# A change to a kernel

A Trainium2 kernel in Tile for eight cores. Each change is traced through the code before it is run; then its result is given, and at the end why.

## The inputs

From the reference program:

~~~python
kernel_name = 'mk_prb_d1_jaxref_r4_b132f3'
~~~

The reference program's inputs, by name, type and shape, before any split over the cores:

~~~text
L0_attn_x: bfloat16 [4, 2048, 256]
L0_attn_Wq: bfloat16 [256, 1024]
L0_attn_bq: bfloat16 [1024]
L0_attn_Wk: bfloat16 [256, 1024]
L0_attn_bk: bfloat16 [1024]
L0_attn_Wv: bfloat16 [256, 1024]
L0_attn_bv: bfloat16 [1024]
L0_attn_Wo: bfloat16 [1024, 256]
L0_attn_bo: bfloat16 [256]
L0_ffn_Wq: bfloat16 [256, 256]
L0_ffn_routers: bfloat16 [255, 256]
L0_ffn_leaf_keys: bfloat16 [256, 256]
L0_ffn_leaf_values: bfloat16 [256, 256]
L0_ffn_Wout_w: bfloat16 [256, 256]
L0_ffn_Wout_b: bfloat16 [256]
~~~

## The kernel

This version passes the check below.

~~~python
import concourse.bass as bass
import concourse.tile as tile
from concourse import mybir
from concourse.libnrt import get_dma_mask_from_physical, logical_to_physical_core_id
BF = mybir.dt.bfloat16
F32 = mybir.dt.float32
ACTF = mybir.ActivationFunctionType
ALU = mybir.AluOpType
EPS_LN = 1e-5
EPS_DEN = 1e-6
E1 = 2.718281828459045
NCH = 8
NARM = 128
GROUPS = [(0, 2), (2, 4), (4, 5), (5, 6), (6, 7), (7, 8)]
def input_shard_spec():
    return {"L0_attn_x": (("core_a", "core_b"), "hbm", None)}
def _peer(arm, rank):
    base = arm.logical - arm.logical % 8
    phys = logical_to_physical_core_id(base + rank, arm.node_id_4)
    return phys % 8, arm.pa.rid, get_dma_mask_from_physical(int(arm) % 128, phys)
def kernel(tc, ins, outs):
    nc = tc.nc
    x = ins["L0_attn_x"]
    out = outs[0]
    outv = out.rearrange("b (h c p) f -> (b h) p c f", h=2, c=NCH, p=128)
    row = lambda b: b.rearrange("(o n) -> o n", o=1)
    with (
        tc.sbuf_pool(name="sb", bufs=1) as sb,
        tc.sbuf_pool(name="wk", bufs=3) as wk,
        tc.manual_schedule(),
    ):
        X = sb.tile([128, NCH, 256], BF, name="X")
        xv = x.rearrange("b (c p) f -> p (b c) f", p=128)
        W = {n: sb.tile([128, 2, 1024], BF, name="W" + n) for n in "kvq"}
        R = {n: sb.tile([128, 1024], BF, name="R" + n) for n in "kv"}
        R["q"] = R["k"]
        brow = {n: sb.tile([1, 1024], BF, name="brow" + n) for n in "kv"}
        brow["q"] = brow["k"]
        Wo = sb.tile([128, 8, 256], BF, name="Wo")
        FWq = sb.tile([128, 2, 256], BF, name="FWq")
        RT_n = sb.tile([128, 2, 256], BF, name="RT_n")
        LV = sb.tile([128, 2, 256], BF, name="LV")
        WO2 = sb.tile([128, 2, 256], BF, name="WO2")
        b1 = sb.tile([128, 256], BF, name="b1")
        b2 = sb.tile([128, 256], BF, name="b2")
        ident = sb.tile([128, 128], BF, name="ident")
        mask = sb.tile([128, 2, 4, 128], BF, name="mask")
        neg1 = sb.tile([128, 1], F32, name="neg1")
        epsln = sb.tile([128, 1], F32, name="epsln")
        junk = sb.tile([128, 1], F32, name="junk")
        Rst = sb.tile([128, 8, 65], BF, name="Rst")
        XN = sb.tile([128, NCH, 256], BF, name="XN")
        Vx = sb.tile([128, NCH, 16, 65], BF, name="Vx")
        nc.sync.dma_start(out=X[:, 0:2, :], in_=xv[:, 0:2, :])
        nc.scalar.dma_start(out=X[:, 2:4, :], in_=xv[:, 2:4, :])
        nc.sync.dma_start(out=X[:, 4:6, :], in_=xv[:, 4:6, :])
        nc.scalar.dma_start(out=X[:, 6:8, :], in_=xv[:, 6:8, :])
        nc.vector.memset(neg1[:], -1.0)
        nc.vector.memset(epsln[:], EPS_LN / (E1 * E1))
        nc.vector.memset(XN[:, :, 0:1], 1.0)
        nc.vector.memset(RT_n[:, 1, :], 0.0)
        nc.scalar.activation(out=junk[:], in_=epsln[:], func=ACTF.Sqrt, bias=epsln[:])
        nc.gpsimd.memset(ident[:], 1.0)
        nc.gpsimd.affine_select(out=ident[:], in_=ident[:], pattern=[[1, 128]], compare_op=ALU.is_equal,
                                fill=0.0, base=0, channel_multiplier=-1)
        kv = lambda w: w.rearrange("(k p) n -> p k n", p=128)
        def load_w(n, eng):
            w, b = ins["L0_attn_W" + n], ins["L0_attn_b" + n]
            eng.dma_start(out=W[n][:], in_=kv(w))
            eng.dma_start(out=R[n][:], in_=w[0:1, :].to_broadcast([128, 1024]))
            eng.dma_start(out=brow[n][:], in_=row(b))
        wkd = ins["L0_attn_Wk"]
        for h in range(2):
            hs = slice(h * 512, (h + 1) * 512)
            nc.sync.dma_start(out=W["k"][:, :, hs], in_=kv(wkd)[:, :, hs])
            nc.sync.dma_start(out=R["k"][:, hs], in_=wkd[0:1, hs].to_broadcast([128, 512]))
            if h == 0:
                nc.sync.dma_start(out=brow["k"][:], in_=row(ins["L0_attn_bk"]))
        rt = ins["L0_ffn_routers"]
        nc.gpsimd.dma_start(out=RT_n[:, 0, :], in_=rt[0:128, :])
        nc.gpsimd.dma_start(out=RT_n[0:127, 1, :], in_=rt[128:255, :])
        nc.gpsimd.dma_start(out=LV[:], in_=kv(ins["L0_ffn_leaf_values"]))
        nc.gpsimd.dma_start(out=WO2[:], in_=kv(ins["L0_ffn_Wout_w"]))
        nc.gpsimd.dma_start(out=FWq[:], in_=kv(ins["L0_ffn_Wq"]))
        nc.gpsimd.memset(Rst[:], 0.0)
        nc.gpsimd.memset(Vx[:, :, :, 64:65], 1.0)
        load_w("v", nc.sync)
        nc.sync.dma_start(out=b1[:], in_=row(ins["L0_attn_bo"]).to_broadcast([128, 256]))
        nc.sync.dma_start(out=b2[:], in_=row(ins["L0_ffn_Wout_b"]).to_broadcast([128, 256]))
        nc.sync.dma_start(out=Wo[:], in_=ins["L0_attn_Wo"].rearrange("(t p) n -> p t n", p=128))
        land = [sb.tile([128, 8, b - a, 256], BF, name=f"land{g}") for g, (a, b) in enumerate(GROUPS)]
        with tc.collective(replica_groups=[list(range(8))],
                           shared_outs=[Rst[:]] + [l[:] for l in land], sems=1 + len(GROUPS)) as cc:
            p8_cm = tc.psum_pool(name="p8", bufs=4)
            p8 = p8_cm.__enter__()
            tick = [0]
            def bank(shape, dt, name, tag=None):
                if tag is None:
                    tag = "an"[tick[0] % 2]
                    tick[0] += 1
                return p8.tile(shape, dt, name=name, tag=tag)
            xnT = sb.tile([128, 2, 1024], BF, name="xnT")
            st6 = sb.tile([128, NCH, 6], F32, name="st6")
            mv = sb.tile([128, NCH, 2], F32, name="mv")
            rs = sb.tile([128, NCH], F32, name="rs")
            def warm(n):
                pw = bank([128, 512], F32, "warm")
                for i in range(n):
                    nc.tensor.matmul(pw[:, 0:128], lhsT=ident[:], rhs=ident[:], start=True, stop=True)
            def ln_a(h):
                cr = range(4 * h, 4 * h + 4)
                for c in cr:
                    nc.vector.bn_stats(out=st6[:, c, :], in_=X[:, c, :])
                    if c % 4:
                        nc.vector.bn_aggr(out=mv[:, c - 1, :], in_=st6[:, c - 1, :])
                nc.vector.bn_aggr(out=mv[:, 4 * h + 3, :], in_=st6[:, 4 * h + 3, :])
                nc.scalar.activation(out=rs[:, 4 * h:4 * h + 4], in_=mv[:, 4 * h:4 * h + 4, 1], func=ACTF.Sqrt,
                                     bias=epsln[:], scale=1.0 / (E1 * E1))
            def ln_b(h):
                h0 = 4 * h
                nc.vector.reciprocal(rs[:, h0:h0 + 4], rs[:, h0:h0 + 4])
                for c in range(h0, h0 + 4):
                    nc.vector.tensor_scalar(out=XN[:, c, 1:256], in0=X[:, c, 1:256], scalar1=mv[:, c, 0:1],
                                            scalar2=rs[:, c:c + 1], op0=ALU.subtract, op1=ALU.mult)
            def ln_c(q):
                ptx = bank([128, 2, 2, 128], BF, "ptx")
                for ci in range(2):
                    for k in range(2):
                        nc.tensor.transpose(ptx[:, k, ci, :], XN[:, 2 * q + ci, k * 128:(k + 1) * 128], ident[:])
                dst = xnT[:, :, q * 256:(q + 1) * 256]
                src = ptx[:].rearrange("p k c t -> p k (c t)")
                if q >= 2:
                    nc.vector.tensor_copy(dst, src)
                else:
                    nc.scalar.copy(dst, src)
                if q == 1:
                    nc.scalar.activation(out=junk[:], in_=neg1[:], func=ACTF.Exp, bias=neg1[:])
            ff = {}
            G = sb.tile([128, 2, 256], BF, name="G")
            P = sb.tile([128, 2, 256], BF, name="P")
            def transpose_w(src):
                p = bank([128, 2, 2, 128], BF, "pw")
                for k in range(2):
                    for m in range(2):
                        nc.tensor.transpose(p[:, k, m, :], src[:, m, k * 128:(k + 1) * 128], ident[:])
                return p
            def evac_w(p, name):
                d = sb.tile([128, 2, 256], BF, name=name)
                nc.scalar.copy(d[:], p[:].rearrange("p k m n -> p k (m n)"))
                return d
            def prep_w(n, eng, h0=0, h1=1024):
                w = h1 - h0
                eng.tensor_tensor(out=W[n][:, :, h0:h1], in0=W[n][:, :, h0:h1],
                                  in1=R[n][:, h0:h1].unsqueeze(1).to_broadcast([128, 2, w]), op=ALU.subtract)
                eng.tensor_scalar(
                    out=W[n][0:1, 0, h0:h1], in0=brow[n][:, h0:h1], scalar1=0.0 if n == "v" else 1.0, scalar2=E1,
                    op0=ALU.add, op1=ALU.mult)
            fq = sb.tile([128, 2, 256], BF, name="fq")
            f0 = sb.tile([128, 2], F32, name="f0")
            warm(36)
            wtr = [transpose_w(RT_n), transpose_w(LV)]
            warm(8)
            ln_a(0)
            ln_a(1)
            ln_b(0)
            ln_b(1)
            for q in range(4):
                ln_c(q)
                if q == 1:
                    wtr.append(transpose_w(WO2))
            prep_w("k", nc.gpsimd, 0, 256)
            prep_w("k", nc.gpsimd, 256, 512)
            prep_w("k", nc.gpsimd, 512, 1024)
            load_w("q", nc.sync)
            nc.vector.tensor_copy(f0[:], FWq[:, :, 0])
            for k in range(2):
                nc.vector.tensor_scalar(out=fq[:, k, :], in0=FWq[:, k, :], scalar1=f0[:, k:k + 1], scalar2=None,
                                        op0=ALU.subtract)
            prep_w("v", nc.gpsimd)
            prep_w("q", nc.gpsimd)
            bs = sb.tile([128, 256], F32, name="bs")
            nc.gpsimd.tensor_tensor(out=bs[:], in0=b1[:], in1=b2[:], op=ALU.add)
            nc.gpsimd.tensor_scalar_mul(bs[:], bs[:], 1.0 / 128)
            nc.gpsimd.memset(mask[:], 1.0)
            nc.gpsimd.affine_select(out=mask[:], in_=mask[:], pattern=[[0, 2], [0, 4], [1, 128]], compare_op=ALU.is_ge,
                                    fill=0.0, base=0, channel_multiplier=-1)
            cs = lambda c: slice(c * 128, (c + 1) * 128)
            KT = sb.tile([128, 8, 1024], BF, name="KT")
            QT = sb.tile([128, 8, 1024], BF, name="QT")
            def proj(w, dst, t):
                for half in range(2):
                    hs = slice(half * 512, (half + 1) * 512)
                    ps = bank([128, 512], F32, "psj")
                    for k in range(2):
                        nc.tensor.matmul(ps[:], lhsT=w[:, k, t * 128:(t + 1) * 128], rhs=xnT[:, k, hs],
                                         start=(k == 0), stop=(k == 1))
                    e = wk.tile([128, 512], BF, name="e")
                    nc.scalar.activation(out=e[:], in_=ps[:], func=ACTF.Exp, scale=1.0 / E1)
                    nc.vector.scalar_tensor_tensor(out=dst[:, t, hs], in0=e[:], scalar=E1, in1=ps[:],
                                                   op0=ALU.min, op1=ALU.max)
            def ffn_g2():
                pg = bank([128, 2, 256], F32, "pg")
                for cb in range(2):
                    for k in range(2):
                        nc.tensor.matmul(pg[:, cb, :], lhsT=fq[:, k, cb * 128:(cb + 1) * 128], rhs=ff["rtT"][:, k, :],
                                         start=(k == 0), stop=(k == 1))
                nc.vector.tensor_copy(G[:], pg[:])
            lvs = sb.tile([128, 2, 2, 128], BF, name="lvs")
            def ffn_p1():
                pair = ff["lvT"][:].rearrange("p k (n two) -> p k n two", two=2)
                nc.gpsimd.tensor_tensor(out=lvs[:, :, 0, :], in0=pair[:, :, :, 1], in1=pair[:, :, :, 0], op=ALU.add)
                nc.gpsimd.tensor_tensor(out=lvs[:, :, 1, :], in0=pair[:, :, :, 1], in1=pair[:, :, :, 0], op=ALU.subtract)
            def ffn_p2():
                pp = bank([128, 2, 256], F32, "pp")
                for mb in range(2):
                    for k in range(2):
                        nc.tensor.matmul(pp[:, mb, :], lhsT=lvs[:, k, mb, :], rhs=ff["woT"][:, k, :],
                                         start=(k == 0), stop=(k == 1))
                nc.vector.scalar_tensor_tensor(out=P[:, 0, :], in0=pp[:, 0, :], scalar=1.0 / 256, in1=bs[:],
                                               op0=ALU.mult, op1=ALU.add)
                nc.vector.tensor_scalar_mul(P[:, 1, :], pp[:, 1, :], 1.0 / 256)
            T = sb.tile([128, NCH, 128], F32, name="T")
            t7T = sb.tile([128, 1024], BF, name="t7T")
            def gates(h):
                pz = bank([128, 4, 128], F32, "pz")
                for ci in range(4):
                    c = 4 * h + ci
                    for k in range(2):
                        nc.tensor.matmul(pz[:, ci, 0:127], lhsT=xnT[:, k, cs(c)], rhs=G[:, k, 0:127],
                                         start=(k == 0), stop=(k == 1))
                nc.scalar.activation(out=T[:, 4 * h:4 * h + 4, 0:127], in_=pz[:, :, 0:127], func=ACTF.Tanh,
                                     scale=0.5 / E1)
            def gates7(h):
                hs = slice(h * 512, (h + 1) * 512)
                pz = bank([128, 512], F32, "pz7")
                for k in range(2):
                    nc.tensor.matmul(pz[:], lhsT=G[:, k, 127:255], rhs=xnT[:, k, hs], start=(k == 0), stop=(k == 1))
                nc.scalar.activation(out=t7T[:, hs], in_=pz[:], func=ACTF.Tanh, scale=0.5 / E1)
            lp = [sb.tile([128, NCH, 1 << l], BF, name=f"lp{l}") for l in range(8)]
            nc.gpsimd.memset(lp[0][:], 1.0)
            tm = sb.tile([128, NCH, 64], F32, name="tm")
            def tree(l):
                n = 1 << l
                nv = lp[l + 1][:].rearrange("p c (n two) -> p c n two", two=2)
                tl = T[:, :, n - 1:2 * n - 1]
                m = tm[:, :, 0:n]
                nc.gpsimd.tensor_tensor(out=m, in0=tl, in1=lp[l][:], op=ALU.mult)
                nc.gpsimd.tensor_tensor(out=nv[:, :, :, 1], in0=lp[l][:], in1=m, op=ALU.add)
                nc.gpsimd.tensor_tensor(out=nv[:, :, :, 0], in0=lp[l][:], in1=m, op=ALU.subtract)
            lpT = sb.tile([128, 2, 1024], BF, name="lpT")
            def lptr(h):
                hs = slice(h * 512, (h + 1) * 512)
                pl = bank([128, 4, 128], BF, "pl")
                for ci in range(4):
                    nc.tensor.transpose(pl[:, ci, :], lp[7][:, 4 * h + ci, :], ident[:])
                nc.scalar.copy(lpT[:, 0, hs], pl[:].rearrange("p c t -> p (c t)"))
                nc.gpsimd.tensor_tensor(out=lpT[:, 1, hs], in0=t7T[:, hs], in1=lpT[:, 0, hs], op=ALU.mult)
            Sb = sb.tile([128, NCH, 8, 65], BF, name="Sb")
            Sf = [sb.tile([128, 8, 65], F32, name=f"Sf{i}") for i in range(5)]
            KTOK = {}
            def ktr(c):
                ptk = bank([128, 8, 128], BF, "ptk")
                for t in range(8):
                    nc.tensor.transpose(ptk[:, t, :], KT[:, t, cs(c)], ident[:])
                kt = wk.tile([128, 8, 128], BF, name="kt")
                if c in (0, 7):
                    nc.vector.tensor_copy(kt[:], ptk[:])
                else:
                    nc.scalar.copy(kt[:], ptk[:])
                KTOK[c] = kt
            def vproj(c):
                for half in range(2):
                    ps = bank([128, 512], F32, "psv")
                    for k in range(2):
                        nc.tensor.matmul(ps[:], lhsT=xnT[:, k, cs(c)], rhs=W["v"][:, k, half * 512:(half + 1) * 512],
                                         start=(k == 0), stop=(k == 1))
                    vsrc, vdst = ps[:].rearrange("p (h e) -> p h e", e=64), Vx[:, c, 8 * half:8 * half + 8, 0:64]
                    if c in (2, 4, 6):
                        nc.vector.tensor_scalar_mul(vdst, vsrc, 1.0 / E1)
                    else:
                        nc.scalar.mul(vdst, vsrc, 1.0 / E1)
            def state(c):
                kt = KTOK.pop(c)
                for a in range(2):
                    asl = slice(4 * a, 4 * a + 4)
                    ps = bank([128, 4, 65], F32, "pst")
                    for p in range(4):
                        t = 4 * a + p
                        for par in range(2):
                            nc.tensor.matmul(ps[par * 64:(par + 1) * 64, p, :],
                                             lhsT=kt[:, t, par * 64:(par + 1) * 64],
                                             rhs=Vx[:, c, 2 * t + par, :], start=True, stop=True)
                    cur = Sf[c % 5][:, asl] if c < NCH - 1 else Sb[:, c, asl]
                    if c == 0:
                        nc.vector.tensor_copy(cur, ps[:])
                    else:
                        nc.vector.tensor_tensor(out=cur, in0=ps[:], in1=Sf[(c - 1) % 5][:, asl], op=ALU.add)
                if c < NCH - 2:
                    nc.gpsimd.tensor_copy(Sb[:, c, :, :], Sf[c % 5][:])
            def kp(t):
                proj(W["k"], KT, t)
                if t < 3:
                    n_ = ("rtT", "lvT", "woT")[t]
                    ff[n_] = evac_w(wtr[t], n_)
                if t == 4:
                    ffn_g2()
            def tr(*ls):
                for l in ls:
                    tree(l)
            def st2(c):
                state(c)
                state(c + 1)
            def gt(h):
                gates(h)
                gates7(h)
            Q = lambda t: proj(W["q"], QT, t)
            for t in range(7):
                kp(t)
            V, T_ = vproj, ktr
            SP = sb.tile([128, NCH, 8, 65], BF, name="SP")
            def mk_sp(c):
                if c:
                    (nc.vector if c < 3 else nc.gpsimd).tensor_tensor(out=SP[:, c], in0=Sb[:, c - 1], in1=Rst[:], op=ALU.add)
            UL = [(0, 0), (1, 0), (0, 1), (1, 1)] + [(c, g) for c in range(2, NCH) for g in range(2)]
            F = sb.tile([128, NCH, 256], BF, name="F")
            AM, ON, OT, PF = {}, {}, {}, {}
            def scores(u):
                c, g = UL[u]
                pa = [bank([128, 4, 128], F32, "pa", "a") for _ in range(2)]
                for p in range(4):
                    t = 4 * g + p
                    for par in range(2):
                        rows = slice(par * 64, par * 64 + 64)
                        nc.tensor.matmul(pa[par][:, p, :], lhsT=KT[rows, t, cs(c)], rhs=QT[rows, t, cs(c)],
                                         start=True, stop=True)
                am = wk.tile([128, 2, 4, 128], BF, name="am", bufs=4)
                dv = u == 1 or (3 < u < 14 and u % 2 == 0)
                if dv:
                    nc.vector.tensor_tensor(out=am[:, 0], in0=pa[0][:], in1=mask[:, 0], op=ALU.mult)
                for par in range(1 if dv else 0, 2):
                    nc.scalar.copy(am[:, par], pa[par][:])
                    nc.gpsimd.affine_select(out=am[:, par], in_=am[:, par], pattern=[[0, 4], [1, 128]],
                                            compare_op=ALU.is_ge, fill=0.0, base=0, channel_multiplier=-1)
                AM[u] = am
            V(0); kp(7); V(1); V(2); T_(0); gt(0); Q(0); gt(1); ffn_p1(); tr(0, 1, 2, 3, 4, 5, 6); Q(1)
            T_(1); Q(2); st2(0); ffn_p2(); Q(3); T_(2); V(3); Q(4); T_(3); V(4); st2(2); T_(4); V(5); T_(5); Q(5); lptr(0); st2(4); Q(6); lptr(1)
            V(6); T_(6); V(7); T_(7); scores(0); st2(6)
            for arm in tc.SwitchCoreId([mybir.EngineType.Pool], n=NARM):
                r = arm.logical % 8
                if r % 2 == 0:
                    pid, rid, m = _peer(arm, r + 1)
                    cc.remote_dma(Rst[:], Sb[:, NCH - 1, :, :], remote_sem=cc.sems[0], pid=pid,
                                  routing_id=rid, dma_engine_mask=m)
                else:
                    src = logical_to_physical_core_id(arm.logical - 1, arm.node_id_4)
                    m = get_dma_mask_from_physical(src, int(arm) % 128)
                    cc.wait_inc(cc.sems[0], bin(m).count("1"), acquire=[Rst[:]])
            def inter(u, v=None):
                c, g = UL[u]
                first = v is None
                if first:
                    v = [bank([128, 4, 65], F32, "pn", "n") for _ in range(2)]
                for p in range(4):
                    t = 4 * g + p
                    for par in range(2):
                        rows = slice(par * 64, par * 64 + 64)
                        nc.tensor.matmul(v[par][:, p, :], lhsT=QT[rows, t, cs(c)],
                                         rhs=(SP[rows, c, t, :] if c else Rst[rows, t, :]),
                                         start=first and p == 0, stop=not first and p == 3)
                return v
            def intra(u, v=None):
                c, g = UL[u]
                am = AM.pop(u)
                first = v is None
                if first:
                    v = [bank([128, 4, 65], F32, "pn", "n") for _ in range(2)]
                for par in range(2):
                    for p in range(4):
                        t = 4 * g + p
                        nc.tensor.matmul(v[par][:, p, :], lhsT=am[:, par, p, :], rhs=Vx[:, c, 2 * t + par, :],
                                         start=first and p == 0, stop=not first and p == 3)
                return v
            def norm(us, vs):
                rden = wk.tile([128, 2, 2, 4], F32, name="rden")
                n = len(us)
                for i, (u, v) in enumerate(zip(us, vs)):
                    c, g = UL[u]
                    if g == 0:
                        ON[c] = wk.tile([128, 16, 64], BF, name="On")
                    for par in range(2):
                        nc.vector.tensor_scalar_add(rden[:, i, par], v[par][:, :, 64], EPS_DEN * E1 * E1)
                nc.vector.reciprocal(rden[:, 0:n], rden[:, 0:n])
                for i, (u, v) in enumerate(zip(us, vs)):
                    c, g = UL[u]
                    onv = ON[c][:, 8 * g:8 * g + 8, :].rearrange("p (b a) e -> p a b e", a=2)
                    for par in range(2):
                        nc.vector.tensor_tensor(out=onv[:, par], in0=v[par][:, :, 0:64],
                                                in1=rden[:, i, par].unsqueeze(2).to_broadcast([128, 4, 64]), op=ALU.mult)
            def otr(u):
                c, g = UL[u]
                po = bank([128, 4, 128], BF, "po", "a")
                Of = ON[c][:].rearrange("p (t a) e -> p t (a e)", a=2)
                for p in range(4):
                    nc.tensor.transpose(po[:, p, :], Of[:, 4 * g + p, :], ident[:])
                ot = wk.tile([128, 4, 128], BF, name="ot", bufs=5)
                if u % 2 == 0 or u == 2 * NCH - 1:
                    nc.vector.tensor_copy(ot[:], po[:])
                else:
                    nc.scalar.copy(ot[:], po[:])
                OT[(c, g)] = ot
            def outproj(c, last=False):
                pf = bank([128, 256], F32, "pf", "a")
                for k in range(2):
                    nc.tensor.matmul(pf[:], lhsT=lpT[:, k, cs(c)], rhs=P[:, k, :], start=(k == 0), stop=False)
                for g in range(2):
                    if last and g == 0:
                        otr(NU - 1)
                    ot = OT.pop((c, g))
                    for p in range(4):
                        nc.tensor.matmul(pf[:], lhsT=ot[:, p, :], rhs=Wo[:, 4 * g + p, :], start=False,
                                         stop=(g == 1 and p == 3))
                nc.vector.tensor_tensor(out=F[:, c, :], in0=pf[:], in1=X[:, c, :], op=ALU.add)
                send(c)
            def send(c):
                for g, (a, b) in enumerate(GROUPS):
                    if b != c + 1:
                        continue
                    for arm in tc.SwitchCoreId([mybir.EngineType.Pool, mybir.EngineType.SP], n=NARM):
                        r = arm.logical % 8
                        if r:
                            pid, rid, m = _peer(arm, 0)
                            cc.remote_dma(land[g][:, r, :, :], F[:, a:b, :], remote_sem=cc.sems[1 + g],
                                          pid=pid, routing_id=rid, dma_engine_mask=m)
                        else:
                            tot = 0
                            for s in range(1, 8):
                                sp = logical_to_physical_core_id(arm.logical + s, arm.node_id_4)
                                tot += bin(get_dma_mask_from_physical(sp, int(arm) % 128)).count("1")
                            nc.sync.dma_start(out=outv[0, :, a:b, :], in_=F[:, a:b, :])
                            cc.wait_inc(cc.sems[1 + g], tot, acquire=[land[g][:]])
                            for d in range(a, b):
                                nc.sync.dma_start(out=outv[1:8, :, d, :].rearrange("s p f -> p s f"),
                                                  in_=land[g][:, 1:8, d - a, :])
            nc.gpsimd.tensor_copy(Sb[:, NCH - 2, :, :], Sf[(NCH - 2) % 5][:])
            Q(7)
            NU = 2 * NCH
            scores(1)
            mk_sp(1)
            v0 = intra(0)
            scores(2)
            inter(0, v0)
            norm([0], [v0])
            v1 = intra(1)
            inter(1, v1)
            norm([1], [v1])
            scores(3)
            mk_sp(2)
            scores(4)
            va = inter(2)
            otr(0)
            intra(2, va)
            norm([2], [va])
            vb = inter(3)
            scores(5)
            otr(1)
            intra(3, vb)
            norm([3], [vb])
            for k in range(2, NCH):
                ua, ub = 2 * k, 2 * k + 1
                if ub + 1 < NU:
                    scores(ub + 1)
                va = inter(ua)
                vb = inter(ub)
                if k + 1 < NCH:
                    mk_sp(k + 1)
                if ub + 2 < NU:
                    scores(ub + 2)
                otr(ua - 2)
                intra(ua, va)
                if k == NCH - 1:
                    norm([ua], [va])
                intra(ub, vb)
                if k == NCH - 1:
                    norm([ub], [vb])
                else:
                    norm([ua, ub], [va, vb])
                otr(ub - 2)
                if k == 2:
                    outproj(0)
                outproj(k - 1)
            otr(NU - 2)
            outproj(NCH - 1, last=True)
            p8_cm.__exit__(None, None, None)
~~~

## The check

Each version is built for the chip and then run in the instruction-level simulator with its race detector on. The run must end, and the outputs must be finite and agree with the reference within bounds. A version can fail by a data race, a semaphore race, a deadlock, NaN or inf, wrong values, a read of memory that it has not written, or a refusal by the build. The simulator fills memory that was never written with NaN and refuses most reads of bytes that still belong to an earlier tile. Tile gives a tile its slot at its first write; tiles of one tag take their slots in the order in which the code first writes them, while other ready work may be reordered; a deadlock over slots is found when the kernel is built.

## Change 1, to the kernel above

~~~diff
--- before.py
+++ after.py
@@ -91,14 +91,15 @@
         land = [sb.tile([128, 8, b - a, 256], BF, name=f"land{g}") for g, (a, b) in enumerate(GROUPS)]
         with tc.collective(replica_groups=[list(range(8))],
                            shared_outs=[Rst[:]] + [l[:] for l in land], sems=1 + len(GROUPS)) as cc:
-            p8_cm = tc.psum_pool(name="p8", bufs=4)
+            p8_cm = tc.psum_pool(name="p8", bufs=1)
             p8 = p8_cm.__enter__()
-            tick = [0]
-            def bank(shape, dt, name, tag=None):
-                if tag is None:
-                    tag = "an"[tick[0] % 2]
-                    tick[0] += 1
-                return p8.tile(shape, dt, name=name, tag=tag)
+            turn = {None: 0, "w": 0, "a": 0, "n": 0}
+            base = {None: (0, 5), "w": (5, 3), "a": (0, 4), "n": (4, 4)}
+            def bank(shape, dt, name, grp=None):
+                lo, n = base[grp]
+                i = lo + turn[grp] % n
+                turn[grp] += 1
+                return p8.tile(shape, dt, name=name, tag=f"b{i}")
             xnT = sb.tile([128, 2, 1024], BF, name="xnT")
             st6 = sb.tile([128, NCH, 6], F32, name="st6")
             mv = sb.tile([128, NCH, 2], F32, name="mv")
@@ -139,7 +140,7 @@
             G = sb.tile([128, 2, 256], BF, name="G")
             P = sb.tile([128, 2, 256], BF, name="P")
             def transpose_w(src):
-                p = bank([128, 2, 2, 128], BF, "pw")
+                p = bank([128, 2, 2, 128], BF, "pw", "w")
                 for k in range(2):
                     for m in range(2):
                         nc.tensor.transpose(p[:, k, m, :], src[:, m, k * 128:(k + 1) * 128], ident[:])
@@ -314,7 +315,10 @@
                 gates(h)
                 gates7(h)
             Q = lambda t: proj(W["q"], QT, t)
-            for t in range(7):
+            for t in range(3):
+                kp(t)
+            base[None], turn[None] = (0, 8), 5
+            for t in range(3, 7):
                 kp(t)
             V, T_ = vproj, ktr
             SP = sb.tile([128, NCH, 8, 65], BF, name="SP")
~~~

### Trace

1. The diff, hunk by hunk.
 - Pool `p8` goes from `bufs=4` with tags "a" and "n" to `bufs=1` with tags `b0`..`b7`.
 - `bank` now picks its tag from `base[grp]` and `turn[grp]`. Groups: default `(0, 5)`, "w" `(5, 3)`, "a" `(0, 4)`, "n" `(4, 4)`.
 - `transpose_w` asks for group "w".
 - The kp loop is split 3 + 4. Between the parts, `base[None], turn[None] = (0, 8), 5`.
 - No semaphore, SBUF tile, shape or matmul operand changes.

2. Space and names. Each PSUM tile takes at most one bank: `[128, 512]` F32 is 2048 bytes, `[128, 8, 128]` BF is 2048, `[128, 4, 65]` F32 is 1040 and is padded to a bank. Eight tags times one buffer is 8 x 2 KiB = 16 KiB, which is what the Trainium skill's PSUM page gives per partition. The old pool, 2 tags x 4, was the same size. A tag that first holds a 1 KiB `pw` and later a 2 KiB `psj` still occupies one padded bank.
 The fourth positional argument of `bank` is "a" for `pa`, `po` and `pf`, "n" for `pn`, and "w" for `pw`. All are keys of both dictionaries. The local name `base` meets only keyword arguments `base=0` and a separate local in `_peer`. No KeyError or refusal arises.

3. Early banks, by hand.
 - `warm(36)`: b0. `wtr` for RT_n and LV: b5, b6. `warm(8)`: b1.
 - `ln_c(0)`: b2. `ln_c(1)`: b3. WO2: b7. `ln_c(2)`: b4. `ln_c(3)`: turn 5, so b0.
 - kp(0): b1, b2. kp(1): b3, b4. kp(2): turns 10 and 11, so b0, b1.
 Does any default tile land on a held `pw`? The default range is b0..b4 throughout this stretch, so none does. The reuse of b0 by `ln_c(3)` follows the warm tile, which nobody reads; its writers are PE matmuls, and the Trainium skill says matmuls complete in program order. The warm matmuls and the transposes all use 128 rows, so no two row tiles meet there.

4. The switch to eight banks. After kp(2), turn 5 of eight gives b5 next: kp(3) takes b5, b6; kp(4) takes b7, b0; `pg` takes b1. Could kp(3) wait for a `pw` whose only reader comes later, closing a cycle? `ff[n_] = evac_w(wtr[t], n_)` runs for t = 0, 1, 2. So b5 is last read in kp(0), b6 in kp(1) and b7 in kp(2), all in code before kp(3). Those copies read only their `pw` tile and write fresh `sb` tiles, so they wait on nothing later. The cycle closes off.

5. Middle stretch.
 - kp(5) b2, b3; kp(6) b4, b5; V(0) b6, b7; kp(7) b0, b1; V(1) b2, b3; V(2) b4, b5; T_(0) b6; gt(0) b7, b0.
 - Q(0) b1, b2; gt(1) b3, b4; Q(1) b5, b6; T_(1) b7; Q(2) b0, b1; st2(0) b2..b5; `pp` b6.
 Each tile's last reader sits in the helper that wrote it: `proj` has ACT Exp then DVE max, `vproj` one copy, `state` a copy or add, `ktr` one copy. So the single buffer of a tag is freed by instructions earlier in code than its next first write. `state` writes `ps` for a = 0 and reads it before a = 1 takes the next bank.

6. Crossing of groups. Continuing the count: V(6) b3, b4; T_(6) b5; V(7) b6, b7; T_(7) b0. Then `scores(0)` takes "a" turns 0 and 1: b0, b1. Is b0 still held? Its `kt` copy for c = 7 on DVE is written before `scores(0)`, and its `kt` slot (bufs=3) comes from kt(4), which `state(4)` in the earlier `st2(4)` used up. So `scores(0)` waits and then proceeds.
 `st2(6)` then takes default b1..b4. Bank b1 is `pa[1]` of `scores(0)`, read by `nc.scalar.copy(am[:, par], pa[par][:])` inside `scores(0)`. `Q(7)` takes b5, b6. `scores(1)` takes b2, b3, last used by `state`; `intra(0)` takes b4, b5, last used by `state(7)` and `Q(7)`. All earlier in code.
 Two groups sharing a tag do not overlay live tiles, because the tag has one slot and the later tile gets it only after release.

7. Long-held accumulators in group "n".
 - `v0` is b4, b5, held through `scores(2)` and `inter(0, v0)` until `norm([0], [v0])`. `scores(2)` draws from b0..b3 only, and no default tile is created after `Q(7)`, so nothing asks for b4 or b5 meanwhile.
 - `v1` is b6, b7. `inter(2)` takes b4, b5 after v0's norm; `inter(3)` takes b6, b7 after v1's norm.
 - In the loop, every trip takes va = b4, b5 and vb = b6, b7. At k = 2 these follow `norm([2], [va])` and `norm([3], [vb])`; at k = 3 they follow `norm([ua, ub], [va, vb])`; at k = 7 the same.
 No accumulator needs a bank whose norm lies ahead.

8. Group "a". `scores` takes two, `otr` one, `outproj` one, modulo four. The only tile held across another request is `pf` with `last`, when `otr(NU - 1)` runs inside. `pf` was first written by the lpT matmuls at turn i, `po` takes i+1 modulo 4, a different bank. The `po` copy to `ot` goes to DVE (u = 15) and does not need `pf` released. First writes follow request order, also for `pa[0]`, `pa[1]`.

9. Accumulation bits and row tiles. `inter` starts a bank with `start=first and p == 0`, and later columns rely on the cleared bits. Does another start strike that bank before `intra` ends? The bank belongs to one live tile, so no. `gates` issues four starts in one bank, but each ci group finishes its k loop first. In `scores` and `inter` the 64-row halves write `pa[0]`/`pa[1]` or `v[0]`/`v[1]`, which are consecutive turns and thus different banks. The Trainium skill warns that different row tiles must not write one bank together; that is kept. When a bank passes to a tile of another row tile, the old tile's readers stand between.

10. Unwritten reads. `pz` is read at columns 0:127 only, which the matmuls write; `rden` reads column 64, written by the 65-wide matmuls. Neither depended on which bank was used.

11. Weighing. No fault was met. The riskiest new access is kp(3)'s write into b5, where a single-buffer tag meets a long-held `pw`; `if t < 3:` with `evac_w` in kp(0) frees it first. Next is the `scores(0)` / `st2(6)` crossing on b0 and b1, closed by the copies in their own helpers. The remaining doubt is only in how slots are released across the core switches, where no PSUM accumulator is open. The forecast is a pass.

Verdict before the run: it passes the check (chance of passing: 94 in 100).

### Result

The version passed the check.

## Why change 1 passed

A near version deadlocked:

~~~text
concourse.bass_interp.DeadlockException: Deadlock detected!
Tile psj_331 (needed by I-332, InstMatmult from kernel.py::196) is waiting for a slot of tag 'b1' of pool 'p8' (bufs=1); all of that tag's slots are held by pw_211.
If the tiles on a line above must be live at the same time, raise bufs= for their tag or give some of them another tag.
Core 0, ins I-333, InstMatmult from kernel.py::196 deadlocked waiting for instruction I-332, InstMatmult from kernel.py::196 to start in instruction I-333
Core 0, ins I-335, InstActivation from kernel.py::199 deadlocked waiting for instruction I-333, InstMatmult from kernel.py::196 to complete in instruction I-335
[cut]
~~~

From that version to this one:

~~~diff
--- before.py
+++ after.py
@@ -94,6 +94,6 @@
             p8_cm = tc.psum_pool(name="p8", bufs=1)
             p8 = p8_cm.__enter__()
-            turn = {None: 0, "a": 0, "n": 0}
-            base = {None: (0, 8), "a": (0, 4), "n": (4, 4)}
+            turn = {None: 0, "w": 0, "a": 0, "n": 0}
+            base = {None: (0, 5), "w": (5, 3), "a": (0, 4), "n": (4, 4)}
             def bank(shape, dt, name, grp=None):
                 lo, n = base[grp]
@@ -141,5 +141,5 @@
             P = sb.tile([128, 2, 256], BF, name="P")
             def transpose_w(src):
-                p = bank([128, 2, 2, 128], BF, "pw")
+                p = bank([128, 2, 2, 128], BF, "pw", "w")
                 for k in range(2):
                     for m in range(2):
@@ -316,5 +316,8 @@
                 gates7(h)
             Q = lambda t: proj(W["q"], QT, t)
-            for t in range(7):
+            for t in range(3):
+                kp(t)
+            base[None], turn[None] = (0, 8), 5
+            for t in range(3, 7):
                 kp(t)
             V, T_ = vproj, ktr
~~~

The easiest place to break was kp(0). `kp(t)` runs `proj(W["k"], KT, t)` before `ff[n_] = evac_w(wtr[t], n_)`, so a `psj` tile that lands on a `pw` bank needs a slot freed only by a later copy. With `bufs=1` each tag has one slot.

Here `base = {None: (0, 5), "w": (5, 3), ...}` and `bank([128, 2, 2, 128], BF, "pw", "w")` put the three `pw` tiles on b5, b6, b7, while default tiles through kp(2) use b0..b4; kp(0) takes b1, b2. The range widens to eight only after kp(2), when all three `evac_w` copies are already written, so kp(3) may take b5, b6.

In the near version everything was default over eight banks: warm b0, `pw` b1, b2, warm b3, `ln_c` b4, b5, WO2 b6, `ln_c` b7, b0, then kp(0) on b1. That is the message: `psj_331` waits for tag b1, held by `pw_211`; the activation I-335 waits behind it through I-333. The freeing copy comes after those activations on ACT in code order. The rule is in the message and the code: when all of a tag's slots are held, one must be released by work that does not itself wait, through data or its engine's order, for the next first write.

Before the change, four slots per tag left free ones beside a held `pw`.

On a chip. No chip run of this version is shown, and a pass in the simulator leaves that open.

The trace in hindsight. The forecast was right, and for the right cause. Step 3 decided it: default tiles stay on b0..b4 while `pw` holds b5..b7. Step 4 covered the later reuse of b5..b7. Their bank counts recount correctly, as do those of steps 5 to 7.

Step 8 is false in "The only tile held across another request is `pf` with `last`": `scores` requests both `pa` tiles before either is read, so `pa[0]` is held across the request for `pa[1]`. They take consecutive turns of four, so they sit in different banks and nothing breaks.

Step 11 ranks kp(3) on b5 as riskiest; the near version broke at kp(0), closed by step 3. The result settles its doubt about slot release across the core switches, for the check only.

To carry over. When pooled PSUM slots become fixed single-slot tags in rotation under `tc.manual_schedule()`, list the tiles whose reader comes much later in the code and count the rotation until it returns to their tags; each return must fall after that reader, unless nothing ahead of the reader on its engine, and nothing that the reader needs, waits for the returning tile.
